# A change to a kernel

A Trainium2 kernel in raw Bass. Each change is traced through the code before it is run; then its result is given, and at the end why.

## The inputs

From the reference program:

~~~python
kernel_name = 'mk_gnn_resnorm_d2_gnn_r8_96c75d'
~~~

The reference program's inputs, by name, type and shape:

~~~text
x: float32 [12500, 64]
src: int32 [412500]
dst: int32 [412500]
edge_attr_2: float32 [412500, 2]
edge_attr_64: float32 [412500, 64]
L1_gnn_flux_Wh: float32 [3, 64, 64]
L1_gnn_flux_bh: float32 [3, 64]
L1_gnn_flux_Wo: float32 [64, 128]
L1_gnn_flux_bo: float32 [128]
L1_gnn_flux_ln_w: float32 [128]
L1_gnn_flux_ln_b: float32 [128]
L1_gnn_a_Wh: float32 [3, 64, 64]
L1_gnn_a_bh: float32 [3, 64]
L1_gnn_a_Wo: float32 [64, 64]
L1_gnn_a_bo: float32 [64]
L1_gnn_a_ln_w: float32 [64]
L1_gnn_a_ln_b: float32 [64]
~~~

## The kernel

This version passes the check below. Parts that the changes do not touch are left out, as marked.

~~~python
from contextlib import ExitStack, contextmanager
import concourse.bass as bass
import concourse.mybir as mybir
F32 = mybir.dt.float32
BF16 = mybir.dt.bfloat16
I32 = mybir.dt.int32
U8 = mybir.dt.uint8
FP8 = mybir.dt.float8e4
ALU = mybir.AluOpType
ACT = mybir.ActivationFunctionType
AX = mybir.AxisListType.X
P = 128
N = 12500
E = 412500
C = 64
K = 16
NB = 4
CH = -(-E // (P * K))
T = CH * K
EP = P * T
J = -(-N // P)
NP = P * J
SLOTS = 64
BLK = 32
NBLK = T // BLK
NEAR = 7
MANY = 4
# ... lines 28 to 35 stand in the diff
ROW = 5 * C
JG = 14
NG = J // JG
GP = 8
PADP = max(p for p in range(1, P + 1) if 2 * (EP - E) % p == 0)
# ... lines 41 to 47 stand in the diff
        self.r, self.place, self.ring = r, place, ring
        self.c = r * ring + place
        self.b, self.b2 = place % ring, place % 2
        self.turn = r + place // ring
        self.turn2 = r * (ring // 2) + place // 2
    def before(self):
        return Chunk(self.r, self.place - 1, self.ring)
def chunks(eng, body, total=CH, ring=NB):
    peel = ring + (total - ring) % ring
    for c in range(peel):
        body(Chunk(0, c, ring))
    with eng.Fori(0, (total - peel) // ring) as r:
        for j in range(ring):
            body(Chunk(r, peel + j, ring))
def early(h, n):
    return isinstance(h.c, int) and h.c < n
@contextmanager
def semaphores(nc):
    held = []
    def sem(name):
        held.append(nc.alloc_semaphore(name))
        return held[-1]
    yield sem
    nc.clear_and_free_semaphores(held)
    nc.all_engine_barrier()
class Chain:
    def __init__(self, eng, sem):
        self.eng, self.sem, self.base, self.n = eng, sem, 0, 0
    def link(self, ins):
        self.n += 1
        ins.then_inc(self.sem, 1)
        self.eng.wait_ge(self.sem, self.base + self.n)
    def at(self, base):
        self.base, self.n = base, 0
def build_program(nc, x, src, dst, nvec, fWh, fbh, fWo, fbo, flw, flb, aWh, abh, aWo, abo, alw, alb, out):
    scratch = lambda name, shape, dt=F32: nc.dram_tensor(name, shape, dt).ap()
    X = scratch("x_layer", (NP, C))
    XP = scratch("x_parts", (P, J * 3 * C), BF16)
    X1 = scratch("x_mid", (NP, C))
    S = scratch("running", (EP, C))
    S4 = scratch("running_flux", (EP, W4))
# ... lines 89 to 95 stand in the diff
    SLOT = scratch("slots", (P, PAIRS * 2 * P), BF16)
    top = ExitStack()
    with top:
        sb = lambda name, shape, dt=F32: top.enter_context(nc.sbuf_tensor(name, shape, dt))
        src_sb = sb("src_sb", [P, T], I32)
        keep = sb("keep", [P, T])
        ident = sb("ident", [P, P])
        eps_col = sb("eps_col", [P, 1])
        end_idx = sb("end_idx", [P, J], I32)
        start_idx = sb("start_idx", [P, J], I32)
        has = sb("has", [P, J])
        cnt = sb("cnt", [P, J])
        rcnt = sb("rcnt", [P, J])
# ... lines 109 to 114 left out
        run_end = sb("run_end", [P, W4])
        carried = sb("carried", [P, W4])
        ones = sb("ones", [P, P])
        b_zero = nc.alloc_semaphore("b_zero")
        front = ExitStack()
        zeros = front.enter_context(nc.sbuf_tensor("zeros", [P, Z], F32))
        with ExitStack() as ctx:
            sb = lambda name, shape, dt=F32: ctx.enter_context(nc.sbuf_tensor(name, shape, dt))
            src_f = sb("src_f", [P, NEAR + T])
# ... lines 124 to 153 stand in the diff
              end_idx, has, cnt, eps_col, alw, alb)
def prepare(nc, src, dst, nvec, NV, FIRST, DST, SRC2, src_sb, src_f, keep, ident, eps_col, first_dst,
            lead_idx, goes_on, passes, ends_here, ones, first_row, zeros):
    with semaphores(nc) as sem_, ExitStack() as ctx:
        sem = lambda name: sem_(f"prep_{name}")
        sb = lambda name, shape, dt=F32: ctx.enter_context(nc.sbuf_tensor(f"prep_{name}", shape, dt))
        wide_src = sb("wide_src", [P, NEAR + T], I32)
        dst_i = sb("dst_i", [P, T], I32)
        dst_f, col = sb("dst_f", [P, T]), sb("col", [P, T])
        low = sb("low", [P, T], I32)
# ... lines 164 to 170 left out
        cleared, zeroed, loaded, consts, order, pool_order = (
            sem(n) for n in ("cleared", "zeroed", "loaded", "consts", "order", "pool_order"))
# ... lines 173 to 175 left out
        block = ctx.enter_context(nc.Block())
        @block.sync
        def _(sp):
            sp.wait_ge(cleared, 3)
            for own, e in ((dst_i[:, :], dst), (wide_src[:, mid], src)):
                sp.dma_start(own[0:P - 1, :], e[0:(P - 1) * T].rearrange("(p t) -> p t", p=P - 1)).then_inc(loaded, 16)
                sp.dma_start(own[P - 1:P, 0:E_LAST], e[(P - 1) * T:E].rearrange("(p t) -> p t", p=1)).then_inc(loaded, 16)
            sp.dma_start(wide_src[1:P, 0:NEAR], src[0:(P - 1) * T].rearrange("(p t) -> p t", p=P - 1)[:, T - NEAR:T]).then_inc(loaded, 16)
            sp.wait_ge(tables, 1)
            sp.dma_start(DST.rearrange("(p t) -> p t", p=P), dst_f[:, :]).then_inc(written, 16)
            sp.wait_ge(tables, 2)
            sp.dma_start(FIRST, firsts[:, :]).then_inc(written, 16)
            sp.wait_ge(tables, 4)
            sp.dma_start(SRC2.rearrange("(p t) c -> p (t c)", p=P), split[:, :, :].rearrange("p t c -> p (t c)")).then_inc(written, 16)
            sp.wait_ge(written, 48)
        @block.scalar
        def _(act):
            act.dma_start(NV[0:E, :], nvec[:, :]).then_inc(nv_done, 16)
            act.wait_ge(zeroed, 1)
            act.dma_start(NV[E:EP, :].rearrange("t c -> (t c)").rearrange("(p t) -> p t", p=PADP),
                          zeros[0:PADP, 0:2 * (EP - E) // PADP]).then_inc(nv_done, 16)
            act.wait_ge(nv_done, 32)
        @block.gpsimd
        def _(pool):
            o = Chain(pool, pool_order)
            pool.memset(zeros[:, :], 0.0).then_inc(zeroed, 1)
            o.link(pool.memset(ident[:, :], 0.0))
            pool.memset(ones[:, :], 1.0).then_inc(consts, 1)
            pool.affine_select(out=ident[:, :], in_=ident[:, :], compare_op=ALU.not_equal, fill=1.0,
                               base=0, pattern=[[-1, P]], channel_multiplier=1).then_inc(consts, 1)
            pool.iota(part_row[:, :], pattern=[[1, 1]], base=0, channel_multiplier=T,
                      allow_small_or_imprecise_dtypes=True).then_inc(consts, 1)
            pool.iota(col[:, :], pattern=[[1, T]], base=0, channel_multiplier=0,
                      allow_small_or_imprecise_dtypes=True).then_inc(consts, 1)
        @block.tensor
        def _(pe):
            pe.wait_ge(consts, 4)
            pe.wait_ge(diag_ready, 2)
            pe.matmul(rows_ps[:, :], ones[:, :], diag[:, :], start=True, stop=True).then_inc(rows_seen, 1)
        @block.vector
        def _(dve):
# ... lines 217 to 230 left out
            dve.tensor_scalar(diag[:, 0:P], ident[:, :], dst_f[:, 0:1], None, ALU.mult).then_inc(diag_ready, 1)
            dve.tensor_scalar(diag[:, P:2 * P], ident[:, :], dst_f[:, T - 1:T], None, ALU.mult).then_inc(diag_ready, 1)
            o.link(dve.tensor_scalar(low[:, :], wide_src[:, mid], P - 1, None, ALU.bitwise_and))
            dve.tensor_copy(split[:, :, 0], low[:, :]).then_inc(tables, 1)
            dve.wait_ge(tables, 3)
            o.link(dve.tensor_scalar(low[:, :], wide_src[:, mid], 7, None, ALU.logical_shift_right))
            dve.tensor_copy(split[:, :, 1], low[:, :]).then_inc(tables, 1)
# ... lines 238 to 243 left out
            o.link(dve.tensor_scalar(col[:, :], dst_f[:, :], dst_f[:, 0:1], None, ALU.is_equal))
            o.link(dve.tensor_reduce(lead[:, :], col[:, :], AX, ALU.add))
            o.link(dve.tensor_scalar(lead[:, :], lead[:, :], part_row[:, 0:1], -1.0, ALU.add, ALU.add))
            dve.tensor_copy(lead_idx[:, :], lead[:, :])
            dve.wait_ge(rows_seen, 1)
            o.link(dve.tensor_copy(first_row[:, :], rows_ps[:, :]))
            fr, lr = first_row[:, 0:P], first_row[:, P:2 * P]
            o.link(dve.tensor_tensor(one_part[:, :], fr, lr, ALU.is_equal))
# ... lines 252 to 258 stand in the diff
        sb = lambda name, shape, dt=F32: ctx.enter_context(nc.sbuf_tensor(f"find_{name}", shape, dt))
        node_id, start, at = sb("node_id", [P, J]), sb("start", [P, J + 1]), sb("at", [P, J])
        slot_id = sb("slot_id", [P, SLOTS])
        idx = [sb(f"idx{i}", [P, J], I32) for i in range(3)]
        less = sb("less", [P, JG, P])
        less2 = sb("less2", [P, JG, P])
        firsts, near = sb("firsts", [P, J, NBLK]), sb("near", [P, J, BLK])
        picked = sb("picked", [P, J, SLOTS, 2], BF16)
        mask = sb("mask", [P, JG, SLOTS], BF16)
        down, wrap = sb("down", [P, P]), sb("wrap", [P, P])
        ident_bf = sb("ident_bf", [P, P], BF16)
        turned_sb = sb("turned_sb", [P, PAIRS, 2, P], BF16)
# ... lines 271 to 276 stand in the diff
        same, same_sum = both[:, 0:T], both[:, T:2 * T]
        end_ps, any_ps = (ctx.enter_context(nc.psum_tensor(n, [P, J], F32)) for n in ("end_ps", "any_ps"))
        turned_ps = [ctx.enter_context(nc.psum_tensor(f"turned_ps{i}", [P, 2, P], F32)) for i in range(2)]
        consts, order, pool_order, starts, ends, asked, told, masked, turned, taken, slots_out = (
# ... lines 281 to 287 stand in the diff
        @block.gpsimd
        def _(pool):
            o = Chain(pool, pool_order)
            pool.iota(node_id[:, :], pattern=[[P, J]], base=0, channel_multiplier=1,
                      allow_small_or_imprecise_dtypes=True).then_inc(consts, 1)
            pool.iota(slot_id[:, :], pattern=[[1, SLOTS]], base=0, channel_multiplier=0,
                      allow_small_or_imprecise_dtypes=True).then_inc(consts, 1)
            o.link(pool.memset(down[:, :], 0.0))
            o.link(pool.memset(wrap[:, :], 0.0))
            pool.affine_select(out=down[:, :], in_=down[:, :], compare_op=ALU.not_equal, fill=1.0,
                               base=-1, pattern=[[-1, P]], channel_multiplier=1).then_inc(consts, 1)
# ... lines 299 to 309 left out
        def _(pe):
# ... lines 311 to 315 left out
            pe.matmul(any_ps[:, 0:1], ones[:, :], big[:, :], start=True, stop=True).then_inc(told, 1)
            for q in range(PAIRS):
                pe.wait_ge(masked, 2 * q // JG + 1)
                if q >= 2:
                    pe.wait_ge(taken, q - 1)
                for i in range(2):
                    mm = pe.matmul(turned_ps[q % 2][:, i, :], picked[:, 2 * q:2 * q + 2, :, i].rearrange("p j s -> p (j s)"),
                                   ident_bf[:, :], start=True, stop=True)
# ... lines 324 to 332 stand in the diff
                if g >= 2:
                    sp.wait_ge(x_split, g - 1)
                elif g == 0:
                    sp.wait_ge(x_clear, 1)
                whole = min(JG, J - 1 - g * JG)
                sp.dma_start(x0[:, g % 2, 0:whole, :],
                             x[g * JG * P:(g * JG + whole) * P, :].rearrange("(j p) c -> p j c", p=P)).then_inc(x_in[g % 2], 16)
                if whole < JG:
                    sp.dma_start(x0[0:N_LAST, g % 2, JG - 1, :], x[(J - 1) * P:N, :]).then_inc(x_in[g % 2], 16)
            for g in range(NG + 1):
                if g < NG:
                    load(g)
                if g:
                    sp.wait_ge(x_split, g)
                    sp.dma_start(XP[:, (g - 1) * JG * 3 * C:g * JG * 3 * C],
# ... lines 348 to 355 stand in the diff
        @block.vector
        def _(dve):
            o = Chain(dve, order)
# ... lines 359 to 364 stand in the diff
                for g in range(NG):
                    b = g % 2
                    n_in = g // 2 + 1 + (g == NG - 1)
                    dve.wait_ge(x_in[b], 16 * n_in)
                    if g >= 2:
                        dve.wait_ge(x_out[b], 16 * (g // 2))
                    if g == NG - 1:
                        o.link(dve.tensor_scalar(x0[:, b, JG - 1, :], x0[:, b, JG - 1, :], real[:, 0:1], None, ALU.mult))
                    split3(o, dve, x0[:, b, :, :], [xp[:, b, :, i * C:(i + 1) * C] for i in range(3)], x0[:, b, :, :])
                    dve.sem_inc(x_split, 1)
            for i in range(3):
                if i == 1:
                    split_x()
                for g in range(NG):
# ... lines 379 to 391 left out
                    elif i == 1:
                        o.link(dve.scalar_tensor_tensor(at[:, js], t[:, js], float(BLK), at[:, js], ALU.mult, ALU.add))
                        dve.tensor_copy(idx[1][:, js], at[:, js]).then_inc(found[1], 1)
# ... lines 395 to 397 left out
            dve.sem_inc(starts, 1)
            for b in range(2):
                dve.wait_ge(x_out[b], 16 * len(range(b, NG, 2)))
# ... lines 401 to 413 left out
            dve.tensor_tensor(big[:, :], big[:, :], most[:, :], ALU.add).then_inc(asked, 1)
            for g in range(NG):
# ... lines 416 to 420 left out
                dve.sem_inc(masked, 1)
            dve.wait_ge(told, 1)
            o.link(dve.tensor_copy(beyond[:, :], any_ps[:, 0:1]))
            o.link(dve.tensor_scalar(has[:, :], cnt[:, :], 0.0, None, ALU.is_gt))
            o.link(dve.tensor_scalar(t[:, :], cnt[:, :], 1.0, None, ALU.max))
            o.link(dve.reciprocal(t[:, :], t[:, :]))
            o.link(dve.tensor_tensor(rcnt[:, :], t[:, :], has[:, :], ALU.mult))
            o.link(dve.tensor_scalar(t[:, :], end[:, :], -1.0, 0.0, ALU.add, ALU.max))
            o.link(dve.tensor_copy(end_idx[:, :], t[:, :]))
            o.link(dve.tensor_scalar(u[:, :], node_id[:, :], float(EP), None, ALU.add))
            o.link(dve.tensor_tensor(t[:, :], start[:, 0:J], u[:, :], ALU.subtract))
# ... lines 432 to 585 stand in the diff
        @block.sync
        def _(sp):
            sp.dma_start(x3[:, :, :], X.rearrange("(j p) c -> p j c", p=P)).then_inc(loaded, 16)
            sp.wait_ge(loaded, 16)
def gcn_pass(nc, tag, table, src_sb, keep, S, run_end):
    with semaphores(nc) as sem_, ExitStack() as ctx:
        sem = lambda name: sem_(f"{tag}_{name}")
        sb = lambda name, shape, dt=F32: ctx.enter_context(nc.sbuf_tensor(f"{tag}_{name}", shape, dt))
# ... lines 594 to 597 left out
        idx_ready, gathered, stored = ([sem(f"{n}{b}") for b in range(NB)] for n in ("idx_ready", "gathered", "stored"))
        issued = sem("issued")
        order = sem("order")
        summed = sem("summed")
        carry_zero = sem("carry_zero")
        Sv = S.rearrange("(p t) c -> p (t c)", p=P)
        with nc.Block() as block:
            @block.sync
            def _(sp):
                def store(c, b):
                    sp.wait_ge(summed, c + 1)
                    sp.dma_start(Sv[:, bass.ds(c * (K * C), K * C)],
                                 rows[:, b, :, :].rearrange("p k c -> p (k c)")).then_inc(stored[b], 16)
                def step(h):
                    if not (early(h, NB)):
                        sp.wait_ge(summed, h.c - (NB - 1))
                    sp.dma_start(idx[:, h.b, :], src_sb[:, bass.ds(h.c * K, K)]).then_inc(idx_ready[h.b], 16)
# ... lines 615 to 619 left out
                for b in range(NB):
                    sp.wait_ge(stored[b], 16 * len(range(b, CH, NB)))
            @block.gpsimd
            def _(pool):
                def step(h):
                    pool.wait_ge(idx_ready[h.b], 16 * (h.turn + 1))
                    if not (early(h, NB)):
                        pool.wait_ge(stored[h.b], 16 * h.turn)
                    pool.sem_inc(issued, 1)
                    for k in range(K):
                        pool.indirect_dma_start(rows[:, h.b, k, :], None, table,
                                                bass.IndirectOffsetOnAxis(ap=idx[:, h.b, k:k + 1], axis=0))\
                            .then_inc(gathered[h.b], 16)
                chunks(pool, step)
            @block.vector
            def _(dve):
                o = Chain(dve, order)
                dve.memset(carry[:, :], 0.0).then_inc(carry_zero, 1)
                def step(h):
                    o.at(h.c * (K + 1))
                    o.link(dve.tensor_copy(kc[:, h.b2, :], keep[:, bass.ds(h.c * K, K)]))
                    dve.wait_ge(gathered[h.b], 16 * K * (h.turn + 1))
                    if early(h, 1):
                        dve.wait_ge(carry_zero, 1)
                    else:
                        dve.wait_ge(summed, h.c)
# ... lines 646 to 649 left out
                    dve.tensor_copy(carry[:, :], rows[:, h.b, K - 1, :]).then_inc(summed, 1)
                chunks(dve, step)
                dve.wait_ge(summed, CH)
                o.at(CH * (K + 1))
                o.link(dve.tensor_copy(run_end[:, 0:C], carry[:, :]))
def mend(nc, sem_, ctx, tag, S, width, run_end, carried, ident, goes_on, passes, ends_here, lead_idx, mended):
    sem = lambda name: sem_(f"{tag}_m_{name}")
    sb = lambda name, shape, dt=F32: ctx.enter_context(nc.sbuf_tensor(f"{tag}_m_{name}", shape, dt))
    parts = [(lo, min(lo + P, width)) for lo in range(0, width, P)]
    n = len(parts)
    turned_ps = [ctx.enter_context(nc.psum_tensor(f"{tag}_m_turned{i}", [P, P], F32)) for i in range(n)]
# ... lines 661 to 663 left out
    turned, swept, turned_back, order, set_ = (sem(s) for s in ("turned", "swept", "turned_back", "order", "set"))
    def pe_part(pe):
        for i, (lo, hi) in enumerate(parts):
            pe.transpose(turned_ps[i][0:hi - lo, :], run_end[:, lo:hi], ident[:, :]).then_inc(turned, 1)
        for i, (lo, hi) in enumerate(parts):
            w = hi - lo
            pe.wait_ge(swept, i + 1)
            pe.transpose(back_ps[i][:, 0:w], coming[0:w, i, :], ident[0:w, 0:w]).then_inc(turned_back, 1)
    def dve_part(dve):
        o = Chain(dve, order)
        for i, (lo, hi) in enumerate(parts):
# ... lines 675 to 679 left out
            dve.tensor_tensor(coming[0:w, i, :], coming[0:w, i, :], ends_here[0:w, :], ALU.mult).then_inc(swept, 1)
# ... lines 681 to 685 left out
        pool.indirect_dma_start(S, bass.IndirectOffsetOnAxis(ap=lead_idx[:, 0:1], axis=0), carried[:, 0:width], None,
                                compute_op=ALU.add).then_inc(mended, 16)
        pool.wait_ge(mended, 16)
    return pe_part, dve_part, pool_part
def node_sums(nc, tag, S, X, run_end, carried, ident, goes_on, passes, ends_here, lead_idx, end_idx, rcnt):
    with semaphores(nc) as sem_, ExitStack() as ctx:
        sem = lambda name: sem_(f"{tag}_{name}")
        sb = lambda name, shape, dt=F32: ctx.enter_context(nc.sbuf_tensor(f"{tag}_{name}", shape, dt))
        sums = sb("sums", [P, J, C])
        mended, scaled, stored = sem("mended"), sem("scaled"), sem("stored")
        fetched = [sem(f"fetched{g}") for g in range(NG)]
        block = ctx.enter_context(nc.Block())
# ... lines 698 to 700 left out
        def _(pe):
            pe_part(pe)
        @block.vector
        def _(dve):
            dve_part(dve)
            for g in range(NG):
                js = slice(g * JG, (g + 1) * JG)
                dve.wait_ge(fetched[g], 16 * JG)
                dve.tensor_tensor(sums[:, js, :], sums[:, js, :],
                                  rcnt[:, js].unsqueeze(2).broadcast_to([P, JG, C]), ALU.mult).then_inc(scaled, 1)
        @block.gpsimd
        def _(pool):
            pool_part(pool)
            for j in range(J):
                pool.indirect_dma_start(sums[:, j, :], None, S,
                                        bass.IndirectOffsetOnAxis(ap=end_idx[:, j:j + 1], axis=0))\
                    .then_inc(fetched[j // JG], 16)
        @block.sync
        def _(sp):
            for g in range(NG):
                sp.wait_ge(scaled, g + 1)
                sp.dma_start(X.rearrange("(j p) c -> p j c", p=P)[:, g * JG:(g + 1) * JG, :],
                             sums[:, g * JG:(g + 1) * JG, :]).then_inc(stored, 16)
            sp.wait_ge(stored, 16 * NG)
# ... lines 725 to 735 left out
def node_mlps(nc, x, x3, X1, T4, B, start_idx, eps_col, ident, fWh, fbh, fWo, fbo, flw, flb, aWh, alw, alb):
    PAD_J = -(-J // GP) * GP
    NGP = PAD_J // GP
    with semaphores(nc) as sem_, ExitStack() as ctx:
        sem = lambda name: sem_(f"mlp_{name}")
        sb = lambda name, shape, dt=F32: ctx.enter_context(nc.sbuf_tensor(f"mlp_{name}", shape, dt))
        ps = lambda name, shape: ctx.enter_context(nc.psum_tensor(f"mlp_{name}", shape, F32))
        x1 = sb("x1", [P, PAD_J, C])
        scratch = sb("scratch", [P, GP, C])
        mean, stat = sb("mean", [P, GP]), sb("stat", [P, GP])
        W = sb("W", [P, 3, P])
        WY = sb("WY", [P, P])
        WO = sb("WO", [P, 2, 2 * C])
# ... lines 749 to 753 left out
        ones = sb("ones", [1, P])
# ... lines 755 to 769 left out
        block = ctx.enter_context(nc.Block())
# ... lines 771 to 799 left out
            o = Chain(dve, sems["order"])
# ... lines 801 to 881 left out
        def _(pe):
            for g in range(NGP):
# ... lines 884 to 886 left out
                for q in range(4):
                    j = g * GP + 2 * q
                    mm = pe.transpose(tp[:, q * P:(q + 1) * P], x1[:, j:j + 2, :].rearrange("p j c -> p (j c)"), ident[:, :])
# ... lines 890 to 894 left out
                for q in range(4):
                    mm = pe.matmul(yp[:, q * P:(q + 1) * P], xT[:, q * P:(q + 1) * P], WY[:, :], start=True, stop=True)
# ... lines 897 to 903 left out
                for bank in range(2):
                    pe.matmul(op[:, bank * 512:(bank + 1) * 512], ones[0:1, :], bo4[0:1, :, :].rearrange("p j c -> p (j c)"),
                              start=True, stop=False)
                    for q in range(2):
                        at = bank * 512 + q * 256
                        mm = pe.matmul(op[:, at:at + 256], hT[2][:, (2 * bank + q) * P:(2 * bank + q + 1) * P],
# ... lines 910 to 912 left out
        def _(pool):
            for g in range(NGP):
                pool.wait_ge(sems["y_done"], g + 1)
                for jj in range(real[g]):
                    pool.indirect_dma_start(B, bass.IndirectOffsetOnAxis(ap=start_idx[:, g * GP + jj:g * GP + jj + 1], axis=0),
                                            row[:, g % 2, jj, 2 * C:3 * C], None).then_inc(scattered[g % 2], 16)
            for b in range(2):
                pool.wait_ge(scattered[b], 16 * sum(real[b::2]))
def flux_pass(nc, T4, B, NV, S4, src_sb, keep, first_dst, run_end, ident, eps_col, aWh, abh, aWo, abo):
    Q = K // 2
    H = K * C // 512
    with semaphores(nc) as sem_, ExitStack() as ctx:
        sem = lambda name: sem_(f"flux_{name}")
        sb = lambda name, shape, dt=F32: ctx.enter_context(nc.sbuf_tensor(f"flux_{name}", shape, dt))
# ... lines 927 to 946 left out
        WO = sb("WO", [P, P])
# ... lines 948 to 951 left out
        ones = sb("ones", [1, P])
# ... lines 953 to 960 left out
        yr_ready, stored = ring("yr_ready", 2), ring("stored", 2)
        Bv = B[0:EP, :].rearrange("(p t) c -> p (t c)", p=P)
# ... lines 963 to 965 left out
        block = ctx.enter_context(nc.Block())
# ... lines 967 to 984 left out
                    sp.wait_ge(sems["summed"], h.c - (NB - 1))
# ... lines 986 to 1000 left out
        def _(pool):
            pool.indirect_dma_start(row_first[:, :], None, T4, bass.IndirectOffsetOnAxis(ap=first_dst[:, 0:1], axis=0))\
                .then_inc(sems["fetched_first"], 16)
            def step(h):
                pool.wait_ge(idx_ready[h.b], 16 * (h.turn + 1))
                if not early(h, NB):
                    pool.wait_ge(sems["v_done"], h.c - (NB - 1))
                pool.sem_inc(sems["issued"], 1)
                for k in range(K):
                    pool.indirect_dma_start(rows[:, h.b, k, :], None, T4,
                                            bass.IndirectOffsetOnAxis(ap=idx[:, h.b, k:k + 1], axis=0))\
                        .then_inc(gathered[h.b], 16)
            chunks(pool, step)
# ... lines 1014 to 1053 left out
                act.wait_ge(sems["summed"], h.c + 1)
# ... lines 1055 to 1167 left out
                    dve.wait_ge(sems["summed"], h.c)
# ... lines 1169 to 1173 left out
                dve.tensor_copy(carry[:, :], run[:, h.b2, :, K - 1]).then_inc(sems["summed"], 1)
# ... lines 1175 to 1180 left out
            dve.wait_ge(sems["summed"], CH)
# ... lines 1182 to 1186 left out
        sem = lambda name: sem_(f"fin_{name}")
        sb = lambda name, shape, dt=F32: ctx.enter_context(nc.sbuf_tensor(f"fin_{name}", shape, dt))
# ... lines 1189 to 1196 left out
        mended, order, loaded, squares, rooted, used, done, stored = (
            sem(n) for n in ("mended", "order", "loaded", "squares", "rooted", "used", "done", "stored"))
        fetched = [sem(f"fetched{b}") for b in range(2)]
        brought = [sem(f"brought{b}") for b in range(2)]
        block = ctx.enter_context(nc.Block())
# ... lines 1202 to 1204 left out
        def _(pe):
            pe_part(pe)
        @block.gpsimd
        def _(pool):
            pool_part(pool)
            for g in range(NG):
                if g >= 2:
                    pool.wait_ge(used, g - 1)
                for jj in range(JG):
                    pool.indirect_dma_start(sums[:, g % 2, jj, :], None, S4,
                                            bass.IndirectOffsetOnAxis(ap=end_idx[:, g * JG + jj:g * JG + jj + 1], axis=0))\
                        .then_inc(fetched[g % 2], 16)
        @block.sync
        def _(sp):
            sp.dma_start(alw_b[:, :], alw.partition_broadcast(P)).then_inc(loaded, 16)
            sp.dma_start(alb_b[:, :], alb.partition_broadcast(P)).then_inc(loaded, 16)
            for g in range(NG):
                if g >= 2:
                    sp.wait_ge(used, g - 1)
                js = slice(g * JG, (g + 1) * JG)
                sp.dma_start(own[:, g % 2, :, :], T4.rearrange("(j p) c -> p j c", p=P)[:, js, 3 * C:5 * C]).then_inc(brought[g % 2], 16)
                sp.dma_start(x1[:, g % 2, :, :], X1.rearrange("(j p) c -> p j c", p=P)[:, js, :]).then_inc(brought[g % 2], 16)
            sp.wait_ge(done, 1)
            sp.dma_start(out[0:(J - 1) * P, :].rearrange("(j p) c -> p j c", p=P), res[:, 0:J - 1, :]).then_inc(stored, 16)
            sp.dma_start(out[(J - 1) * P:N, :], res[0:N_LAST, J - 1, :]).then_inc(stored, 16)
            sp.wait_ge(stored, 32)
        @block.scalar
        def _(act):
            for g in range(NG):
                act.wait_ge(squares, g + 1)
                act.activation(stat[:, :], stat[:, :], ACT.Sqrt, bias=eps4_col[:, 0:1], scale=1.0 / C).then_inc(rooted, 1)
# ... lines 1236 to 1282 left out
~~~

## The check

Each version is built for the chip and then run in the instruction-level simulator with its race detector on. The run must end, and the outputs must be finite and agree with the reference within bounds. A version can fail by a data race, a semaphore race, a deadlock, NaN or inf, wrong values, a read of memory that it has not written, or a refusal by the build. The simulator fills memory that was never written with NaN and refuses most reads of bytes that still belong to an earlier tile. The race detector takes semaphore waits and drains, with what follows from them, as order. Queue order serves between TensorE's matmuls and transposes, except in the row-tile case below; on another engine it does not order a compute instruction's write after an earlier compute instruction's read, whatever the distance. It also counts as data races, when nothing orders them, two engines on one PSUM bank and 32-partition quadrant, reads included; two matmuls from different row tiles of one tiling mode into one bank and quadrant; and two Pool instructions in which different Q7 cores both read or both write the same 16 partitions, the cores being counted from each operand's start partition. A wait on an engine's compute instruction covers its earlier compute instructions. Most reads of SBUF or PSUM bytes last written under another tensor's name are refused, padding included.

## Change 1, to the kernel above

~~~diff
--- before.py
+++ after.py
@@ -28,8 +28,11 @@
 PAIRS = J // 2
 GN = 8
 STEPS = P // GN
-VALS = P + J
-AROW = J * P
+NBK = 16
+BLOCKS = P // NBK
+QUAD = 4
+QUADS = P // QUAD
+WROW = P * 2 * J
 E_LAST = E - (P - 1) * T
 N_LAST = N - (J - 1) * P
 W4 = 2 * C + 2
@@ -41,7 +44,7 @@
 EPS = 1e-5
 PAD_DST = 128 * P - 1
 assert J % JG == 0 and CH > NB and P == 128 and J < P and T % BLK == 0 and 2 * SLOTS == P and JG % 2 == 0
-CLEARS = 64
+CLEARS = 2 * PAIRS
 Z = T * C // CLEARS
 class Chunk:
     def __init__(self, r, place, ring=NB):
@@ -89,7 +92,7 @@
     B = scratch("first_rows", (EP + NP, C))
     T4 = scratch("table", (NP, ROW))
     NV = scratch("nvec_padded", (EP, 2))
-    A = scratch("adjacency", (J * P, AROW), U8)
+    A = scratch("adjacency", (PAIRS * P, WROW), U8)
     FIRST = scratch("block_firsts", (P, NBLK))
     DST = scratch("dst_padded", (EP,))
     SRC2 = scratch("src_split", (EP, 2), BF16)
@@ -124,30 +127,33 @@
             first_row = sb("first_row", [P, 2 * P])
             prepare(nc, src, dst, nvec, NV, FIRST, DST, SRC2, src_sb, src_f, keep, ident, eps_col, first_dst,
                     lead_idx, goes_on, passes, ends_here, ones, first_row, zeros)
-            find_nodes(nc, x, XP, B, b_zero, zeros, FIRST, DST, SRC2, SLOT, src_f, first_row, ident, ones, cnt, has, rcnt, end_idx,
+            find_nodes(nc, x, XP, FIRST, DST, SRC2, SLOT, src_f, first_row, ident, ones, cnt, has, rcnt, end_idx,
                        start_idx, beyond)
-        build_matrix(nc, SLOT, A, B, b_zero, zeros)
-        nc.clear_and_free_semaphores([b_zero])
-        nc.all_engine_barrier()
-        front.close()
         middle = ExitStack()
-        x3 = middle.enter_context(nc.sbuf_tensor("x3", [P, J, C], F32))
+        x_parts = [middle.enter_context(nc.sbuf_tensor(f"x_parts{i}", [P, J, 3 * C], BF16)) for i in range(2)]
+        x3 = x_parts[1].bitcast(F32)[:, :, 0:C]
         general = nc.values_load(beyond[0:1, 0:1], min_val=0, max_val=2 * P)
         with nc.If(general == 0):
             nc.all_engine_barrier()
-            dense_layers(nc, A, XP, x3, rcnt)
+            first_layer(nc, SLOT, A, XP, B, b_zero, zeros, x_parts, rcnt)
+            nc.all_engine_barrier()
+            later_layers(nc, A, x_parts, x3, rcnt)
             nc.all_engine_barrier()
         with nc.Else():
             nc.all_engine_barrier()
+            clear_rows(nc, B, b_zero, zeros)
             for layer, table in ((1, x), (2, X), (3, X)):
                 gcn_pass(nc, f"l{layer}", table, src_sb, keep, S, run_end)
                 node_sums(nc, f"n{layer}", S, X, run_end, carried, ident, goes_on, passes, ends_here,
                           lead_idx, end_idx, rcnt)
             bring(nc, X, x3)
             nc.all_engine_barrier()
+        nc.clear_and_free_semaphores([b_zero])
+        nc.all_engine_barrier()
         node_mlps(nc, x, x3, X1, T4, B, start_idx, eps_col, ident, fWh, fbh, fWo, fbo, flw, flb,
                   aWh, alw, alb)
         middle.close()
+        front.close()
         flux_pass(nc, T4, B, NV, S4, src_sb, keep, first_dst, run_end, ident, eps_col,
                   aWh, abh, aWo, abo)
         final(nc, S4, T4, X1, out, run_end, carried, ident, goes_on, passes, ends_here, lead_idx,
@@ -252,7 +258,7 @@
             o.link(dve.tensor_tensor(goes_on[:, 1:P], fr[:, 1:P], lr[:, 0:P - 1], ALU.is_equal))
             o.link(dve.tensor_tensor(passes[:, 1:P], goes_on[:, 1:P], one_part[:, 0:P - 1], ALU.mult))
             o.link(dve.tensor_scalar(ends_here[:, 0:P - 1], passes[:, 1:P], -1.0, 1.0, ALU.mult, ALU.add))
-def find_nodes(nc, x, XP, B, b_zero, zeros, FIRST, DST, SRC2, SLOT, src_f, first_row, ident, ones, cnt, has, rcnt, end_idx,
+def find_nodes(nc, x, XP, FIRST, DST, SRC2, SLOT, src_f, first_row, ident, ones, cnt, has, rcnt, end_idx,
                start_idx, beyond):
     with semaphores(nc) as sem_, ExitStack() as ctx:
         sem = lambda name: sem_(f"find_{name}")
@@ -271,6 +277,7 @@
         hits, most, t, u, end = sb("hits", [P, NBLK]), sb("most", [P, 1]), sb("t", [P, J]), sb("u", [P, J]), sb("end", [P, J])
         big = sb("big", [P, 1])
         real = sb("real", [P, 1])
+        high_base = sb("high_base", [P, 1])
         x0 = sb("x0", [P, 2, JG, C])
         both = sb("both", [P, 2 * T], BF16)
         xp = both[:, 0:2 * JG * 3 * C].rearrange("p (b j c) -> p b j c", b=2, j=JG)
@@ -281,7 +288,7 @@
             sem(n) for n in ("consts", "order", "pool_order", "starts", "ends", "asked", "told", "masked",
                              "turned", "taken", "slots_out"))
         x_in, x_out = ([sem(f"{n}{b}") for b in range(2)] for n in ("x_in", "x_out"))
-        x_clear, x_split = sem("x_clear"), sem("x_split")
+        x_clear, x_split, second_tile = sem("x_clear"), sem("x_split"), sem("second_tile")
         found = [sem(f"found{i}") for i in range(3)]
         fetched = [[sem(f"fetched{i}_{g}") for g in range(NG)] for i in range(3)]
         block = ctx.enter_context(nc.Block())
@@ -324,9 +331,12 @@
                 mm.then_inc(turned, 1)
         @block.scalar
         def _(act):
+            act.wait_ge(second_tile, 2)
             for q in range(PAIRS):
                 act.wait_ge(turned, q + 1)
-                act.activation(turned_sb[:, q, :, :], turned_ps[q % 2][:, :, :], ACT.Copy).then_inc(taken, 1)
+                act.activation(turned_sb[:, q, 0, :], turned_ps[q % 2][:, 0, :], ACT.Copy)
+                act.activation(turned_sb[:, q, 1, :], turned_ps[q % 2][:, 1, :], ACT.Identity, bias=high_base[:, 0:1])\
+                    .then_inc(taken, 1)
         @block.sync
         def _(sp):
             def load(g):
@@ -348,8 +358,6 @@
                                  xp[:, (g - 1) % 2, :, :].rearrange("p j c -> p (j c)")).then_inc(x_out[(g - 1) % 2], 16)
             for b in range(2):
                 sp.wait_ge(x_out[b], 16 * len(range(b, NG, 2)))
-            for z in range(CLEARS - PAIRS):
-                sp.dma_start(B[0:EP, :].rearrange("(p t) c -> p (t c)", p=P)[:, z * Z:(z + 1) * Z], zeros[:, :]).then_inc(b_zero, 16)
             sp.wait_ge(taken, PAIRS)
             sp.dma_start(SLOT, turned_sb[:, :, :, :].rearrange("p q i n -> p (q i n)")).then_inc(slots_out, 16)
             sp.wait_ge(slots_out, 16)
@@ -359,6 +367,8 @@
             dve.wait_ge(consts, 4)
             o.link(dve.tensor_copy(ident_bf[:, :], ident[:, :]))
             o.link(dve.memset(start[:, J:J + 1], float(E)))
+            dve.memset(high_base[0:SLOTS, :], 0.0).then_inc(second_tile, 1)
+            dve.memset(high_base[SLOTS:P, :], float(J)).then_inc(second_tile, 1)
             dve.memset(x0[:, (NG - 1) % 2, :, :], 0.0).then_inc(x_clear, 1)
             o.link(dve.tensor_scalar(real[:, :], node_id[:, J - 1:J], float(N), None, ALU.is_lt))
             def split_x():
@@ -432,154 +442,209 @@
             o.link(dve.tensor_tensor(t[:, :], t[:, :], has[:, :], ALU.mult))
             o.link(dve.tensor_tensor(t[:, :], t[:, :], u[:, :], ALU.add))
             o.link(dve.tensor_copy(start_idx[:, :], t[:, :]))
-def build_matrix(nc, SLOT, A, B, b_zero, zeros):
+def first_layer(nc, SLOT, A, XP, B, b_zero, zeros, parts, rcnt):
+    now, new = parts
     with semaphores(nc) as sem_, ExitStack() as ctx:
-        sem = lambda name: sem_(f"bld_{name}")
-        sb = lambda name, shape, dt=F32: ctx.enter_context(nc.sbuf_tensor(f"bld_{name}", shape, dt))
+        sem = lambda name: sem_(f"one_{name}")
+        sb = lambda name, shape, dt=F32: ctx.enter_context(nc.sbuf_tensor(f"one_{name}", shape, dt))
+        value = sb("value", [P, 2 * J])
+        values = sb("values", [P, 2 * J, NBK], BF16)
         slot = sb("slot", [P, 2, 2, P], BF16)
-        hot = sb("hot", [P, 2, VALS, P], BF16)
-        win = sb("win", [P, 2, 2, J, P], U8)
-        count = [[ctx.enter_context(nc.psum_tensor(f"count{s}_{half}", [P, 2, 512], F32)) for half in range(2)]
-                 for s in range(2)]
-        hot_ready, counted, taken = (sem(n) for n in ("hot_ready", "counted", "taken"))
-        issued, storing = sem("issued"), sem("storing")
+        low = sb("low", [P, 2, P, NBK], BF16)
+        high = sb("high", [P, 2, 2 * J, NBK], BF16)
+        win = sb("win", [P, 2, P, 2, J], U8)
+        xw, rest = sb("xw", [P, 2, C]), sb("rest", [P, 2, C])
+        xp = sb("xp", [P, 2, 3, C], BF16)
+        count = [ctx.enter_context(nc.psum_tensor(f"one_count{s}", [P, 2, 512], F32)) for s in range(2)]
+        acc = [ctx.enter_context(nc.psum_tensor(f"one_acc{i}", [P, 512], F32)) for i in range(2)]
+        listed, hot_ready, counted, taken, issued, storing = (
+            sem(n) for n in ("listed", "hot_ready", "counted", "taken", "issued", "storing"))
+        summed, made, order, values_set = (sem(n) for n in ("summed", "made", "order", "values_set"))
+        x_in = [sem(f"x_in{g}") for g in range(NG)]
         brought, stored = ([sem(f"{n}{b}") for b in range(2)] for n in ("brought", "stored"))
         block = ctx.enter_context(nc.Block())
+        Bv = B[0:EP, :].rearrange("(p t) c -> p (t c)", p=P)
+        @block.gpsimd
+        def _(pool):
+            pool.iota(value[:, :], pattern=[[1, 2 * J]], base=0, channel_multiplier=0,
+                      allow_small_or_imprecise_dtypes=True).then_inc(listed, 1)
         @block.sync
         def _(sp):
             def store(h):
-                sp.wait_ge(taken, (h.c + 1) * 2 * STEPS)
+                sp.wait_ge(taken, (h.c + 1) * QUADS)
                 sp.sem_inc(storing, 1)
-                for half in range(2):
-                    sp.dma_start(A[bass.ds((2 * h.c + half) * P, P), :],
-                                 win[:, h.b, half, :, :].rearrange("p j n -> p (j n)")).then_inc(stored[h.b], 16)
+                sp.dma_start(A[bass.ds(h.c * P, P), :],
+                             win[:, h.b, :, :, :].rearrange("p n h j -> p (n h j)")).then_inc(stored[h.b], 16)
             def step(h):
                 if not early(h, 2):
-                    sp.wait_ge(hot_ready, h.c - 1)
+                    sp.wait_ge(hot_ready, (h.c - 1) * BLOCKS)
                     sp.sem_inc(storing, 1)
                 sp.dma_start(slot[:, h.b, :, :].rearrange("p i n -> p (i n)"),
                              SLOT[:, bass.ds(h.c * 2 * P, 2 * P)]).then_inc(brought[h.b], 16)
+                for i in range(2):
+                    sp.dma_start(Bv[:, bass.ds((2 * h.c + i) * Z, Z)], zeros[:, :]).then_inc(b_zero, 16)
                 if not early(h, 2):
                     store(h.before().before())
             chunks(sp, step, PAIRS, 2)
             for c in range(PAIRS - 2, PAIRS):
                 store(Chunk(0, c, 2))
             for b in range(2):
-                sp.wait_ge(stored[b], 32 * len(range(b, PAIRS, 2)))
+                sp.wait_ge(stored[b], 16 * len(range(b, PAIRS, 2)))
+            sp.wait_ge(b_zero, 16 * CLEARS)
         @block.vector
         def _(dve):
+            o = Chain(dve, order)
+            dve.wait_ge(listed, 1)
+            dve.tensor_copy(values[:, :, :], value[:, :].unsqueeze(2).broadcast_to([P, 2 * J, NBK])).then_inc(values_set, 1)
+            dve.wait_ge(values_set, 1)
+            def finish(h):
+                o.at(h.c * 8)
+                dve.wait_ge(summed, h.c + 1)
+                o.link(dve.tensor_reduce(xw[:, :, :], acc[h.b][:, 0:6 * C].rearrange("p (h t c) -> p h c t", h=2, t=3), AX, ALU.add))
+                o.link(dve.tensor_tensor(xw[:, :, :], xw[:, :, :],
+                                         rcnt[:, bass.ds(2 * h.c, 2)].unsqueeze(2).broadcast_to([P, 2, C]), ALU.mult))
+                split3(o, dve, xw[:, :, :], [xp[:, :, i, :] for i in range(3)], rest[:, :, :])
+                o.link(dve.tensor_copy(new[:, bass.ds(2 * h.c, 2), :], xp[:, :, :, :].rearrange("p h t c -> p h (t c)")))
+                dve.sem_inc(made, 1)
             def step(h):
                 dve.wait_ge(brought[h.b], 16 * (h.turn + 1))
-                if not early(h, 2):
-                    dve.wait_ge(counted, (h.c - 1) * 2 * STEPS)
-                for v in range(VALS):
-                    low = v < P
-                    ins = dve.tensor_scalar(hot[:, h.b, v, :], slot[:, h.b, 0 if low else 1, :],
-                                            float(v + 1 if low else v - P), None, ALU.is_equal)
-                ins.then_inc(hot_ready, 1)
+                for k in range(BLOCKS):
+                    if not early(h, 1) or k >= 2:
+                        dve.wait_ge(counted, h.c * QUADS + (k - 1) * (NBK // QUAD))
+                    ns = slice(k * NBK, (k + 1) * NBK)
+                    dve.tensor_tensor(low[:, k % 2, :, :], values[:, 1:P + 1, :],
+                                      slot[:, h.b, 0, ns].unsqueeze(1).broadcast_to([P, P, NBK]), ALU.is_equal)
+                    dve.tensor_tensor(high[:, k % 2, :, :], values[:, :, :],
+                                      slot[:, h.b, 1, ns].unsqueeze(1).broadcast_to([P, 2 * J, NBK]), ALU.is_equal)\
+                        .then_inc(hot_ready, 1)
+                    if k == 1 and not early(h, 2):
+                        finish(h.before().before())
             chunks(dve, step, PAIRS, 2)
+            for c in range(PAIRS - 2, PAIRS):
+                finish(Chunk(0, c, 2))
         @block.tensor
         def _(pe):
+            def dense(h, half, j):
+                mm = pe.matmul(acc[h.b][:, half * 3 * C:(half + 1) * 3 * C], win[:, h.b, :, half, j].bitcast(FP8),
+                               now[:, j, :], start=(j == 0), stop=(j == J - 1))
+                if half == 1 and j == J - 1:
+                    mm.then_inc(summed, 1)
             def step(h):
-                pe.wait_ge(hot_ready, h.c + 1)
-                for s in range(STEPS):
+                for s in range(QUADS):
+                    if s % (NBK // QUAD) == 0:
+                        pe.wait_ge(hot_ready, h.c * BLOCKS + s // (NBK // QUAD) + 1)
                     if s >= 2 or not early(h, 1):
-                        pe.wait_ge(taken, h.c * 2 * STEPS + 2 * (s - 1))
-                    for i in range(GN):
-                        n = s * GN + i
-                        for half in range(2):
-                            r = slice(half * SLOTS, (half + 1) * SLOTS)
-                            to = count[s % 2][half][:, i // 4, (i % 4) * J:(i % 4 + 1) * J]
-                            mm = pe.matmul(to, hot[r, h.b, 0:P, n], hot[r, h.b, P:VALS, n], start=True, stop=True)
-                            if i == GN - 1:
-                                mm.then_inc(counted, 1)
+                        pe.wait_ge(taken, h.c * QUADS + s - 1)
+                    for i in range(QUAD):
+                        n = (s * QUAD + i) % NBK
+                        k = s // (NBK // QUAD) % 2
+                        mm = pe.matmul(count[s % 2][:, i // 2, (i % 2) * 2 * J:(i % 2 + 1) * 2 * J],
+                                       low[:, k, :, n], high[:, k, :, n], start=True, stop=True)
+                    mm.then_inc(counted, 1)
+                    if early(h, 1) or s < 2:
+                        continue
+                    before = h.before()
+                    if s == 2:
+                        if early(h, 2):
+                            for g in range(NG):
+                                pe.wait_ge(x_in[g], 16)
+                        if not early(h, 3):
+                            pe.wait_ge(made, h.c - 2)
+                        pe.wait_ge(taken, h.c * QUADS)
+                    for at in range((s - 2) * 2 * J // (QUADS - 2), (s - 1) * 2 * J // (QUADS - 2)):
+                        dense(before, at // J, at % J)
             chunks(pe, step, PAIRS, 2)
+            last = Chunk(0, PAIRS - 1, 2)
+            pe.wait_ge(taken, PAIRS * QUADS)
+            pe.wait_ge(made, PAIRS - 2)
+            for at in range(2 * J):
+                dense(last, at // J, at % J)
+            pe.sem_inc(issued, 1)
         @block.scalar
         def _(act):
-            Bv = B[0:EP, :].rearrange("(p t) c -> p (t c)", p=P)
+            for g in range(NG):
+                cols = slice(g * JG * 3 * C, (g + 1) * JG * 3 * C)
+                act.dma_start(now[:, g * JG:(g + 1) * JG, :].rearrange("p j c -> p (j c)"), XP[:, cols]).then_inc(x_in[g], 16)
             def step(h):
                 if not early(h, 2):
-                    act.wait_ge(stored[h.b], 32 * h.turn)
-                for s in range(STEPS):
-                    for half in range(2):
-                        act.wait_ge(counted, h.c * 2 * STEPS + 2 * s + half + 1)
-                        act.sem_inc(issued, 1)
-                        to = win[:, h.b, half, :, s * GN:(s + 1) * GN].bitcast(FP8).rearrange("p j (b n) -> p b n j", b=2)
-                        act.activation(to, count[s % 2][half][:, :, 0:4 * J].rearrange("p b (n j) -> p b n j", n=4),
-                                       ACT.Copy, saturate=True).then_inc(taken, 1)
-                act.dma_start(Bv[:, bass.ds((h.c + CLEARS - PAIRS) * Z, Z)], zeros[:, :]).then_inc(b_zero, 16)
+                    act.wait_ge(stored[h.b], 16 * h.turn)
+                    act.wait_ge(summed, h.c - 1)
+                for s in range(QUADS):
+                    act.wait_ge(counted, h.c * QUADS + s + 1)
+                    act.activation(win[:, h.b, s * QUAD:(s + 1) * QUAD, :, :].bitcast(FP8).rearrange("p (b n) h j -> p b (n h j)", b=2),
+                                   count[s % 2][:, :, 0:4 * J], ACT.Copy, saturate=True).then_inc(taken, 1)
             chunks(act, step, PAIRS, 2)
-            act.wait_ge(b_zero, 16 * CLEARS)
+def clear_rows(nc, B, b_zero, zeros):
+    Bv = B[0:EP, :].rearrange("(p t) c -> p (t c)", p=P)
+    with nc.Block() as block:
+        @block.sync
+        def _(sp):
+            for z in range(CLEARS):
+                sp.dma_start(Bv[:, z * Z:(z + 1) * Z], zeros[:, :]).then_inc(b_zero, 16)
+            sp.wait_ge(b_zero, 16 * CLEARS)
 def split3(o, dve, whole, parts, rest):
     o.link(dve.tensor_copy(parts[0], whole))
     o.link(dve.tensor_tensor(rest, whole, parts[0], ALU.subtract))
     o.link(dve.tensor_copy(parts[1], rest))
     o.link(dve.tensor_tensor(rest, rest, parts[1], ALU.subtract))
     o.link(dve.tensor_copy(parts[2], rest))
-def dense_layers(nc, A, XP, x3, rcnt):
+def later_layers(nc, A, parts, x3, rcnt):
     with semaphores(nc) as sem_, ExitStack() as ctx:
-        sem = lambda name: sem_(f"d_{name}")
-        sb = lambda name, shape, dt=F32: ctx.enter_context(nc.sbuf_tensor(f"d_{name}", shape, dt))
-        parts = [sb(f"parts{i}", [P, J, 3 * C], BF16) for i in range(2)]
-        win = sb("win", [P, 2, J * P], U8)
-        xw = sb("xw", [P, 2, C])
-        rest = sb("rest", [P, C])
-        xp = sb("xp", [P, 2, 3 * C], BF16)
-        acc = [ctx.enter_context(nc.psum_tensor(f"d_acc{i}", [P, 512], F32)) for i in range(2)]
-        x_in = [sem(f"x_in{g}") for g in range(NG)]
+        sem = lambda name: sem_(f"two_{name}")
+        sb = lambda name, shape, dt=F32: ctx.enter_context(nc.sbuf_tensor(f"two_{name}", shape, dt))
+        win = sb("win", [P, 2, P, 2, J], U8)
+        xw, rest = sb("xw", [P, 2, C]), sb("rest", [P, 2, C])
+        xp = sb("xp", [P, 2, 3, C], BF16)
+        acc = [ctx.enter_context(nc.psum_tensor(f"two_acc{i}", [P, 512], F32)) for i in range(2)]
         brought = [sem(f"brought{b}") for b in range(2)]
         issued, summed, order, made = (sem(n) for n in ("issued", "summed", "order", "made"))
         block = ctx.enter_context(nc.Block())
         @block.sync
         def _(sp):
-            for layer in range(3):
+            for layer in range(2):
                 def step(h):
                     if layer or not early(h, 2):
-                        sp.wait_ge(summed, layer * J + h.c - 1)
-                    sp.dma_start(win[:, h.b, :], A[bass.ds(h.c * P, P), :]).then_inc(brought[h.b], 16)
-                chunks(sp, step, J, 2)
+                        sp.wait_ge(summed, layer * PAIRS + h.c - 1)
+                    sp.dma_start(win[:, (h.b + layer) % 2, :, :, :].rearrange("p n h j -> p (n h j)"),
+                                 A[bass.ds(h.c * P, P), :]).then_inc(brought[(h.b + layer) % 2], 16)
+                chunks(sp, step, PAIRS, 2)
         @block.tensor
         def _(pe):
-            for layer in range(3):
-                now = parts[layer % 2]
+            for layer in range(2):
+                now = parts[1 - layer]
                 def step(h):
-                    pe.wait_ge(brought[h.b], 16 * (layer * (J // 2) + h.turn + 1))
+                    b = (h.b + layer) % 2
+                    pe.wait_ge(brought[b], 16 * (layer * ((PAIRS + 1 - b) // 2) + h.turn + 1))
                     if not early(h, 2):
-                        pe.wait_ge(made, layer * J + h.c - 1)
+                        pe.wait_ge(made, layer * PAIRS + h.c - 1)
                     elif layer:
-                        pe.wait_ge(made, layer * J)
+                        pe.wait_ge(made, layer * PAIRS)
                     pe.sem_inc(issued, 1)
-                    for j in range(J):
-                        if layer == 0 and early(h, 1) and j % JG == 0:
-                            pe.wait_ge(x_in[j // JG], 16)
-                        mm = pe.matmul(acc[h.b][:, 0:3 * C], win[:, h.b, j * P:(j + 1) * P].bitcast(FP8),
-                                       now[:, j, :], start=(j == 0), stop=(j == J - 1))
+                    for half in range(2):
+                        for j in range(J):
+                            mm = pe.matmul(acc[b][:, half * 3 * C:(half + 1) * 3 * C], win[:, b, :, half, j].bitcast(FP8),
+                                           now[:, j, :], start=(j == 0), stop=(j == J - 1))
                     mm.then_inc(summed, 1)
-                chunks(pe, step, J, 2)
+                chunks(pe, step, PAIRS, 2)
         @block.vector
         def _(dve):
             o = Chain(dve, order)
-            for layer in range(3):
-                new = parts[1 - layer % 2]
+            for layer in range(2):
                 def step(h):
-                    o.at(layer * J * 7 + h.c * (1 if layer == 2 else 7))
-                    dve.wait_ge(summed, layer * J + h.c + 1)
-                    xh = xw[:, h.b, :]
-                    o.link(dve.tensor_reduce(xh, acc[h.b][:, 0:3 * C].rearrange("p (t c) -> p c t", t=3), AX, ALU.add))
-                    if layer == 2:
-                        dve.tensor_scalar(x3[:, bass.ds(h.c, 1), :], xh.unsqueeze(1), rcnt[:, bass.ds(h.c, 1)], None, ALU.mult)\
-                            .then_inc(made, 1)
+                    b = (h.b + layer) % 2
+                    o.at(layer * PAIRS * 8 + h.c * (8 if layer == 0 else 1))
+                    dve.wait_ge(summed, layer * PAIRS + h.c + 1)
+                    o.link(dve.tensor_reduce(xw[:, :, :], acc[b][:, 0:6 * C].rearrange("p (h t c) -> p h c t", h=2, t=3), AX, ALU.add))
+                    scale = rcnt[:, bass.ds(2 * h.c, 2)].unsqueeze(2).broadcast_to([P, 2, C])
+                    if layer == 1:
+                        dve.tensor_tensor(x3[:, bass.ds(2 * h.c, 2), :], xw[:, :, :], scale, ALU.mult).then_inc(made, 1)
+                        dve.wait_ge(made, PAIRS + h.c + 1)
                         return
-                    o.link(dve.tensor_scalar(xh, xh, rcnt[:, bass.ds(h.c, 1)], None, ALU.mult))
-                    split3(o, dve, xh, [xp[:, h.b, i * C:(i + 1) * C] for i in range(3)], rest[:, :])
-                    dve.tensor_copy(new[:, bass.ds(h.c, 1), :], xp[:, h.b, :].unsqueeze(1)).then_inc(made, 1)
-                    dve.wait_ge(made, layer * J + h.c + 1)
-                chunks(dve, step, J, 2)
-        @block.scalar
-        def _(act):
-            for g in range(NG):
-                cols = slice(g * JG * 3 * C, (g + 1) * JG * 3 * C)
-                act.dma_start(parts[0][:, g * JG:(g + 1) * JG, :].rearrange("p j c -> p (j c)"), XP[:, cols]).then_inc(x_in[g], 16)
+                    o.link(dve.tensor_tensor(xw[:, :, :], xw[:, :, :], scale, ALU.mult))
+                    split3(o, dve, xw[:, :, :], [xp[:, :, i, :] for i in range(3)], rest[:, :, :])
+                    o.link(dve.tensor_copy(parts[0][:, bass.ds(2 * h.c, 2), :], xp[:, :, :, :].rearrange("p h t c -> p h (t c)")))
+                    dve.sem_inc(made, 1)
+                chunks(dve, step, PAIRS, 2)
 def bring(nc, X, x3):
     with semaphores(nc) as sem, nc.Block() as block:
         loaded = sem("x3_loaded")
~~~

### Trace

**Step 1. The hunks in order.**
- Constants: `VALS`, `AROW` go; `NBK=16`, `BLOCKS`, `QUAD=4`, `QUADS`, `WROW` come.
- `CLEARS = 64` becomes `2 * PAIRS`; `Z = T * C // CLEARS` follows it, sizing `zeros` and the clears of `B`.
- `A` becomes `(PAIRS * P, WROW)`.
- `build_program`: `x_parts`, with `x3` a view of `x_parts[1]`; `zeros` lives longer; `first_layer`/`later_layers` in the If, `clear_rows` in the Else; `b_zero` is freed after both.
- `find_nodes`: `high_base`, `second_tile`; two activations per pair; its clears of `B` go.
- `first_layer` merges matrix build and layer 1: `values`, `low`, `high`, `win`, PSUM `count`, `acc`.
- `later_layers`: two layers over pairs, `win`, `acc`, `brought`, `made`.

**Step 2. Constants.** P·K = 2048. 201·2048 = 411648 is below E = 412500, so CH = 202, T = 3232, EP = 413696. J = 98, PAIRS = 49, QUADS = 32, BLOCKS = 8, WROW = 25088, CLEARS = 98. `zeros` also feeds the `NV` tail: 2·1196 = 2392 elements; PADP = 104 gives 23 columns, inside any Z considered here.

**Step 3. Do the clears still cover B?** A partition of `Bv` has T·C = 206848 columns. Before, 206848 / 64 = 3232 exactly. Now `Z` = 206848 // 98 = 2110, and 98·2110 = 206780. Columns 206780..206847, 68 of them, remain. In `first_layer` the writes are `Bv[:, bass.ds((2 * h.c + i) * Z, Z)]`: at h.c = 0 columns 0 and 2110 start; at h.c = 24, i = 1 the start is 103390; at h.c = 48, i = 1 the start is 97·2110 = 204670, ending at 206780. `clear_rows` has the same range and the same end. So row T-1 = 3231 of every partition, 64 columns, and the last four columns of row 3230 are written by neither branch. The printed assertion does not test `T * C % CLEARS`.

**Step 4. Does something else write those columns?** `node_mlps` scatters into `B` at `start_idx`, one row for each real node. Row p·T + 3231 is written only where a node's run starts at that edge, or where nothing else does. There are 128 such rows and 12500 nodes over 413696 edge positions, so about one edge in 33 starts a run, and nearly all these rows stay unwritten. `B` is a scratch DRAM tensor that no other printed line writes. The old clears in `find_nodes` and `build_matrix` are gone.

**Step 5. Are they read?** `flux_pass` has `Bv = B[0:EP, :].rearrange("(p t) c -> p (t c)", p=P)` and walks all CH chunks with K rows each; chunk 201 covers rows 3216..3231. The load itself is among the lines left out, but the view spans every row and `summed` is awaited up to CH. The rows therefore enter the flux arithmetic as never-written bytes. This is a finding, met late in the run; the earlier places still need checking.

**Step 6. Slot values.** Partitions 0..63 of a turned pair are the even j and 64..127 the odd. `high_base` is 0 and J there, both memsets counted by `second_tile` and awaited with 2. An empty slot's low value 0 never equals `values[:, 1:P + 1, :]`, so its high hit multiplies by zero. Values up to 195 are exact in bf16. `taken` sits on the second activation, and a wait on it covers the first.

**Step 7. Hot buffers.** Chunk 0, k = 2 waits `counted` ≥ 4, the four quads of block 0. Chunk 1, k = 0 waits 32 - 4 = 28, through block 6, the same buffer. Chunk 48, k = 1 waits 1536. PE waits `hot_ready` ≥ 8c + block + 1. `slot` is reloaded after `hot_ready` ≥ 8(c-1), so chunk c-2 is through. All closed by these waits.

**Step 8. PSUM.** Each `count` takes two banks, 392 columns used in each; the two `acc` take one each at 384 columns: six banks. PE at quad s waits `taken` ≥ 32c + s - 1, so quad s-2 was evacuated. Half 1's `start=True` clears bits over the bank only after half 0 has finished its 98 matmuls, and the skill's PSUM page says the bits go but not the data. Before dense(c-1), `made` ≥ c-2 means chunk c-3, the same bank, was reduced. The tail waits 47 for chunk 48 on bank 0, last held by 46.

**Step 9. Can the merged layer deadlock?** ACT at chunk c wants `summed` ≥ c-1, given by PE during step c-1, and the store of c-2, issued by SP in step c after `hot_ready` ≥ 8(c-1). DVE's finish(c-2) at chunk c, k = 1 wants the same `summed`; PE step c-1 needs no hot block beyond chunk c-1. No cycle. At c = 2: `summed` ≥ 1 from PE step 1, reached with `x_in` loaded by ACT's queue first.

**Step 10. Layout and chain.** The activation writes (n h j), two n per bank, matching `(i % 2) * 2 * J`. `finish` links 1 + 1 + 5 + 1 = 8, as `o.at(h.c * 8)` says.

**Step 11. `later_layers`.** Buffer (c + layer) % 2 equals global index parity, since 49 is odd. `brought` counts 25 and 24 for b = 0, 1, as `(PAIRS + 1 - b) // 2`. Layer 1 starts after `made` ≥ 49. It reads `parts[0]` while `x3` overwrites `parts[1]`, whose last readers were layer 0's matmuls, all covered by `summed`.

**Step 12. Space.** In `first_layer` the printed new tensors come to about 81 KB, `x_parts` 75264 bytes, `zeros` 8440, `src_sb` and `keep` 25856; with the small tables this stays well below 208 KiB. `node_mlps` cannot be totalled.

**Step 13. Weighing.** Synchronisation closes everywhere traced. The floor in `Z` certainly leaves 68 columns per partition of `B` unwritten. The forecast is a failure when `flux_pass` takes in the last rows: a read of never-written scratch, with its NaN fill as the visible sign. NaN reported on the way is the close second label.

Verdict before the run: it reads memory that it has not written, or goes out of bounds (chance of passing: 6 in 100).

### Result

The version produced NaN or inf.

~~~text
NonfiniteError: first_rows has 8500 nan elements, 6.4849853515625%
~~~

## Trying a fix

Step 3 found the fault: the changed `CLEARS` floors `Z`, leaving 68 columns of each `first_rows` partition uncleared. The message's 8500 is 125·68, 204 below 128·68, as scattered rows can explain; 8500 at 6.48 percent implies 131072 = 128·1024 elements, one chunk of `K * C` columns.

~~~diff
--- before.py
+++ after.py
@@ -47,4 +47,6 @@
 CLEARS = 2 * PAIRS
 Z = T * C // CLEARS
+LEFT = T * C - CLEARS * Z
+assert 0 < LEFT <= Z
 class Chunk:
     def __init__(self, r, place, ring=NB):
@@ -491,5 +493,6 @@
             for b in range(2):
                 sp.wait_ge(stored[b], 16 * len(range(b, PAIRS, 2)))
-            sp.wait_ge(b_zero, 16 * CLEARS)
+            sp.dma_start(Bv[:, T * C - LEFT:T * C], zeros[:, 0:LEFT]).then_inc(b_zero, 16)
+            sp.wait_ge(b_zero, 16 * (CLEARS + 1))
         @block.vector
         def _(dve):
@@ -582,5 +585,6 @@
             for z in range(CLEARS):
                 sp.dma_start(Bv[:, z * Z:(z + 1) * Z], zeros[:, :]).then_inc(b_zero, 16)
-            sp.wait_ge(b_zero, 16 * CLEARS)
+            sp.dma_start(Bv[:, T * C - LEFT:T * C], zeros[:, 0:LEFT]).then_inc(b_zero, 16)
+            sp.wait_ge(b_zero, 16 * (CLEARS + 1))
 def split3(o, dve, whole, parts, rest):
     o.link(dve.tensor_copy(parts[0], whole))
~~~

In either branch the 98 clears end at column 206780 and one more covers the last 68, inside `zeros` and disjoint from the rest. The wait becomes 16·99 = 1584, which 99 transfers reach exactly. No tensor grows. The failed run had already passed the dense layers and reached the read of `first_rows`, so only a fault in the values or in a later read could still be hidden; that seems unlikely. Chance of passing: 91 in 100.

The patched version passed the check.

The pass confirms the 68-column tail and, in the branch taken, the total of 1584; the other branch was not run, nor was the patched version on a chip. The patch cures the fault and takes back none of the change, for one more transfer in each branch. The forecast's "only a fault in the values or in a later read" is false: a later race or deadlock could also have been hidden. Its "had already passed the dense layers" guesses the branch, and the read is left out.

## Why change 1 failed

The check's rule decides the case: scratch memory that was never written is NaN, and floor division gives no sign of its remainder. Before the change `CLEARS = 64` divided the width exactly, 64·3232 = 206848, so the clears reached the last column.

On a chip (not run) these bytes would be whatever the DRAM held, and likely enter the flux sums as wrong values; the reading lines are left out.

The trace in hindsight. Step 3 decided it. One clause is false: step 4's "or where nothing else does". A row of `B[0:EP]` gets a scatter only where a run starts, since a node without edges has `start_idx` at EP plus its node id, past those rows; the conclusion of step 4 stands. The recount agrees on 2110, 204670, 23 columns of the `NV` tail, waits 4, 28 and 1536, `made` 47, eight links, counts 25 and 24, and 75264 and 8440 bytes. Step 13 and the verdict put the read of unwritten bytes first and NaN second; the result came under NaN, so the verdict had the right fault under the wrong label. Step 5 rested on a left-out load, which the size of the access in the message supports. Step 6 rested on left-out lines for the value of an empty slot. The failing run, which ended on the NaN in `first_rows`, had by then gone through the synchronisation closed in steps 7 to 9 and 11 with no report, if it took the dense branch. The patched version leaves those waits as they were and passed, which bears them out too if the run took the dense branch, as is likely; the branch not taken stays untested.

To carry over. When a change alters the number of pieces that clear a buffer, multiply pieces by the floored piece size and compare with the full width. If they differ, ask whether the rest is read before anything else writes it. Then check that each issuing loop and final wait uses the same count.
